# A change to a kernel

A Trainium2 kernel in raw Bass. Each change is traced through the code before it is run; then its result is given, and at the end why.

## The inputs

From the reference program:

~~~python
kernel_name = 'mk_gnn_resnorm_d4_gnn_r16_b4ee9a'
~~~

The reference program's inputs, by name, type and shape:

~~~text
x: float32 [6250, 128]
src: int32 [200000]
dst: int32 [200000]
edge_attr_3: float32 [200000, 3]
edge_weight1: float32 [200000, 1]
L0_gnn_t_emb: float32 [128]
L0_gnn_g1: float32 [128]
L0_gnn_bn1: float32 [128]
L0_gnn_W1: float32 [128, 128]
L0_gnn_b1: float32 [128]
L0_gnn_Wt1: float32 [128, 128]
L0_gnn_bt1: float32 [128]
L0_gnn_g2: float32 [128]
L0_gnn_bn2: float32 [128]
L0_gnn_W2: float32 [128, 128]
L0_gnn_b2: float32 [128]
L0_gnn_Wt2: float32 [128, 128]
L0_gnn_bt2: float32 [128]
L1_gnn_W: float32 [128, 128]
L1_gnn_att_src: float32 [4, 32]
L1_gnn_att_dst: float32 [4, 32]
L1_gnn_bias: float32 [128]
L2_gnn_Wq: float32 [128, 128]
L2_gnn_bq: float32 [128]
L2_gnn_Wk: float32 [128, 128]
L2_gnn_bk: float32 [128]
L2_gnn_Wv: float32 [128, 128]
L2_gnn_bv: float32 [128]
L2_gnn_We1: float32 [128, 1]
L2_gnn_be1: float32 [128]
L2_gnn_We2: float32 [8, 128]
L2_gnn_be2: float32 [8]
L2_gnn_Wo: float32 [128, 128]
L2_gnn_bo: float32 [128]
L2_gnn_ln_g: float32 [128]
L2_gnn_ln_b: float32 [128]
L3_gnn_W_msg: float32 [256, 128]
L3_gnn_b_msg: float32 [128]
L3_gnn_W_upd: float32 [256, 128]
L3_gnn_b_upd: float32 [128]
~~~

## The kernel

This version passes the check below. Parts that the changes do not touch are left out, as marked.

~~~python
import itertools
import math
from contextlib import ExitStack
import concourse.bass as bass
from concourse import mybir
F32 = mybir.dt.float32
BF16 = mybir.dt.bfloat16
I32 = mybir.dt.int32
ALU = mybir.AluOpType
ACT = mybir.ActivationFunctionType
AX = mybir.AxisListType
P = 128
N = 6250
C = 128
E = 200000
# ... lines 16 to 20 left out
EP = 125
EC = E // EP
G = 2
# ... lines 24 to 29 left out
BODY = 16
HALF = BODY // 2
QUARTER = BODY // 4
QUARTERS = BODY // QUARTER
GB = BODY // G
# ... lines 35 to 37 left out
T = NG * G
IT = T // BODY
# ... lines 40 to 44 left out
assert NB % BC == 0 and EP * EC == E and EC % BODY == 0 and T % P == 0
# ... lines 46 to 54 left out
class Link:
    def __init__(self, sem):
        self.sem, self.base, self.n, self.turn, self.per = sem, 0, 0, 0, 0
    def loop(self, turn, per):
        self.base += self.n
        self.turn, self.per, self.n = turn, per, 0
    def end(self, turns):
        assert self.n == self.per, (self.n, self.per)
        self.base += turns * self.per
        self.turn, self.per, self.n = 0, 0, 0
    def __call__(self, eng, ins):
        ins.then_inc(self.sem, 1)
        self.n += 1
        eng.wait_ge(self.sem, self.turn * self.per + self.base + self.n)
class Bufs:
    pass
def allocate(nc, ctx, a, out):
# ... lines 72 to 82 left out
    k.sem = phase_sem
# ... lines 84 to 94 left out
    k.ramp = sb("ramp", [P, P])
# ... lines 96 to 107 left out
    k.wide = k.acc[:, 0:BODY * 2 * C].rearrange("p (m c) -> p m c", c=2 * C)
    k.maxa = sb("maxa", [P, NB * H1])
    k.idx = sb("idx", [P, T + BODY], I32)
    k.loc = sb("loc", [P, T + G])
    k.cut = sb("cut", [P, T])
    k.block_of = {"dst": sb("block_dst", [1, NG + 1], I32), "src": sb("block_src", [1, NG + 1], I32)}
    k.big = sb("big", [P, T * H2])
    sizes = (BODY * A2, BODY * P, 2 * G * P, 4 * G * C)
    room = sb("room", [P, sum(sizes)])
    ends = [sum(sizes[:m + 1]) for m in range(4)]
    k.gat = room[:, 0:ends[0]].rearrange("p (m c) -> p m c", c=A2)
# ... lines 119 to 122 left out
    k.stage = sb("stage", [P, BODY], I32)
# ... lines 124 to 127 left out
    k.psum = [k.psum_pair[i // 2][:, i % 2 * 512:(i % 2 + 1) * 512] for i in range(8)]
    k.w = {n: sb("m_" + n, [P, C]) for n in MATS}
    k.top = {n: sb("t_" + n, [P, C]) for n in HALVES}
    k.bot = {n: sb("b_" + n, [P, C]) for n in HALVES}
    k.v = {n: sb("v_" + n, [P, C]) for n in VECS + ATTS}
    k.be2 = sb("be2", [P, H2])
    k.temb = sb("temb", [P, 1])
    k.be1 = sb("be1", [P, 1])
# ... lines 136 to 145 stand in the diff
    k.raw_s, k.raw_d = k.acc[0:EP, 0:EC].bitcast(I32), k.acc[0:EP, EC:2 * EC].bitcast(I32)
    k.shifted = k.acc[0:EP, 2 * EC:3 * EC].bitcast(I32)
    k.scan, k.posf = k.acc[0:EP, 3 * EC:4 * EC], k.acc[0:EP, 0:EC]
    lasting = lambda name: ctx.enter_context(nc.semaphore(name))
    k.gathered = [lasting(f"gathered{i}") for i in range(BODY)]
    k.gathered_base = 0
    k.const = lasting("const")
    k.passed = lasting("passed")
    return k
def load_phase(nc, k):
# ... lines 156 to 159 left out
    with nc.Block() as block:
        @block.sync
        def _(sp):
            count = [0]
            def load(dst, src):
                sp.dma_start(dst, src).then_inc(loaded, 16)
                count[0] += 16
            load(k.raw_s, a["src"].rearrange("(p c) -> p c", p=EP))
            load(k.raw_d, a["dst"].rearrange("(p c) -> p c", p=EP))
            load(k.w_f, a["edge_weight1"].rearrange("(p c) o -> p (c o)", p=EP))
# ... lines 170 to 185 left out
        def _(act):
            act.wait_ge(filled, 2)
            half = P * T // 2 // P
            rows = k.by_src_dram.rearrange("(p s r) f -> p s (r f)", p=P, s=2)
            for s in range(2):
                act.dma_start(rows[:, s, :], pattern[:, 0:half * 4]).then_inc(zero_done, 16)
            rows = k.by_dst_dram.rearrange("(p s r) f -> p s (r f)", p=P, s=2)
            for s in range(2):
                act.dma_start(rows[:, s, :], pattern[:, half * 4:half * 6]).then_inc(zero_done, 16)
            act.wait_ge(zero_done, 64)
        @block.gpsimd
        def _(pool):
            pool.iota(k.ramp_i[:, :], pattern=[[1, P]], base=0, channel_multiplier=0).then_inc(iotas, 1)
            pool.iota(k.idx[:, 0:NG], pattern=[[1, NG]], base=0, channel_multiplier=0).then_inc(iotas, 1)
            pool.iota(k.row_i[:, :], pattern=[[1, 1]], base=0, channel_multiplier=1).then_inc(iotas, 1)
        @block.vector
        def _(dve):
            half = P * T // 2 // P
            link(dve, dve.memset(pattern[:, 0:half * 6], 0.0))
            p4 = pattern[:, 0:half * 4].rearrange("p (r f) -> p r f", f=4)
            p2 = pattern[:, half * 4:half * 6].rearrange("p (r f) -> p r f", f=2)
            dve.memset(p4[:, :, 1:2], PAD).then_inc(filled, 1)
            dve.memset(p2[:, :, 1:2], PAD).then_inc(filled, 1)
            dve.memset(k.ones[:, :], 1.0)
            dve.wait_ge(iotas, 3)
            dve.tensor_copy(k.loc[:, 0:NG], k.idx[:, 0:NG])
            link(dve, dve.tensor_copy(k.ramp[:, :], k.ramp_i[:, :]))
            link(dve, dve.tensor_copy(k.row[:, :], k.row_i[:, :]))
            dve.tensor_scalar(k.ident[:, :], k.ramp[:, :], k.row[:, 0:1], None, ALU.is_equal)
            dve.tensor_scalar(k.below[:, :], k.ramp[:, :], k.row[:, 0:1], None, ALU.is_gt)
            dve.tensor_scalar(k.upto[:, :], k.ramp[:, :], k.row[:, 0:1], None, ALU.is_ge).then_inc(k.const, 1)
def fields_phase(nc, k):
    link = Link(k.sem("field_step"))
# ... lines 219 to 225 stand in the diff
                link(dve, dve.tensor_scalar(k.shifted, raw, P - 1, None, ALU.bitwise_and))
                link(dve, dve.tensor_copy(loc, k.shifted))
class Rank:
    def __init__(self, k, key):
        self.k, self.key = k, key
        self.counted, self.summed, self.rounded, self.ended, self.compared, self.tabled, self.tabled_read, \
            self.picked, self.merged = (k.sem(f"{key}_{s}") for s in (
                "counted", "summed", "rounded", "ended", "compared", "tabled", "tabled_read", "picked", "merged"))
        self.link = Link(k.sem(key + "_step"))
        self.spans = [(lo, min(lo + 512, EC)) for lo in range(0, EC, 512)]
        self.cnt = k.tmp[:, 0:NB]
        self.col_i, self.col = k.st[0:NB, 0, 0:1].bitcast(I32), k.st[0:NB, 0, 1:2]
        self.group = k.loc[0:NB, 0:NG]
        self.past = k.cut[0:NB, 0:NG]
    def tensor(self, pe):
        k, ps, cnt = self.k, self.k.psum, self.cnt
        pe.wait_ge(self.counted, 1)
        pe.matmul(ps[0][:, 0:NB], k.ones[0:EP, :], cnt[0:EP, :], start=True, stop=True)
        pe.matmul(ps[1][0:EP, 0:NB], k.below[0:EP, 0:EP], cnt[0:EP, :], start=True, stop=True)
        pe.matmul(ps[2][0:NB, 0:1], cnt[0:EP, :], k.ones[0:EP, 0:1], start=True, stop=True)\
# ... lines 246 to 253 left out
        def add(rows, start, stop):
            for m, (lo, up) in enumerate(self.spans):
                last = pe.matmul(ps[m][0:EP, 0:up - lo], k.ident[0:EP, 0:EP], rows[:, lo:up], start=start,
# ... lines 257 to 259 left out
        with pe.Fori(0, NB) as b:
# ... lines 261 to 263 left out
    def vector(self, dve):
        k, ps, link, cnt = self.k, self.k.psum, self.link, self.cnt
        hi = {"src": k.shi, "dst": k.dhi}[self.key]
# ... lines 267 to 270 left out
        with dve.Fori(0, NB) as b:
            link.loop(b, 1)
            link(dve, dve.tensor_scalar(k.mask, hi, k.ramp[0:EP, bass.ds(b, 1)], 0.0, ALU.is_equal,
                                        ALU.add, accum_out=cnt[0:EP, bass.ds(b, 1)]))
        link.end(NB)
        dve.sem_inc(self.counted, 1)
# ... lines 277 to 280 left out
        link(dve, dve.tensor_tensor_scan(pre[0:EP, :], tot[0:EP, :], k.zeros[:, 0:NB], 0.0, ALU.add, ALU.add))
        link(dve, dve.tensor_tensor(pre[0:EP, :], pre[0:EP, :], tot[0:EP, :], ALU.subtract))
        link(dve, dve.scalar_tensor_tensor(k.offs[0:EP, :], pre[0:EP, :], float(GE), ps[1][0:EP, 0:NB],
# ... lines 284 to 291 left out
        table = k.block_of[self.key]
# ... lines 293 to 296 left out
        with dve.Fori(0, NB) as b:
            link.loop(b, 2)
            link(dve, dve.tensor_scalar(k.mask, hi, k.ramp[0:EP, bass.ds(b, 1)], None, ALU.is_equal))
            link(dve, dve.tensor_tensor_scan(k.scan, k.mask, k.zeros, k.offs[0:EP, bass.ds(b, 1)],
                                             ALU.add, ALU.add))
            dve.wait_ge(self.merged, b + 1)
            dve.tensor_tensor(k.posf, k.scan, k.mask, ALU.mult).then_inc(self.picked, 1)
            dve.wait_ge(self.picked, b + 1)
        link.end(NB)
        dve.wait_ge(self.merged, NB + 2)
        for m, (lo, up) in enumerate(self.spans):
            link(dve, dve.tensor_copy(k.posf[:, lo:up], ps[m][0:EP, 0:up - lo]))
        slot = k.pos[self.key]
        link(dve, dve.tensor_scalar(slot, k.posf, -1.0, None, ALU.add))
        link(dve, dve.tensor_scalar(k.shifted, slot, 7, None, ALU.arith_shift_right))
        link(dve, dve.tensor_copy(k.scan, k.shifted))
        link(dve, dve.tensor_scalar(k.shifted, slot, P - 1, None, ALU.bitwise_and))
# ... lines 314 to 349 stand in the diff
        self.hot, self.taken, self.zeroed, self.summed = (k.sem("deg_" + n) for n in (
            "hot", "taken", "zeroed", "summed"))
        self.link = Link(k.sem("deg_step"))
        self.lo = k.wk[:, 0:G * C].bitcast(BF16).rearrange("p (r c) -> p r c", r=4)
        self.hi = k.wk[:, G * C:2 * G * C].bitcast(BF16).rearrange("p (r c) -> p r c", r=4)
        self.none = k.wk[:, 2 * G * C:3 * G * C].bitcast(BF16)[0:EP, 0:P]
        self.dest = k.psum[7][:, 0:NB]
    def vector(self, dve):
        k = self.k
        dve.memset(self.none, 0.0).then_inc(self.zeroed, 1)
# ... lines 360 to 366 stand in the diff
        dve.wait_ge(self.summed, 1)
        self.link(dve, dve.tensor_copy(k.deg[:, :], self.dest))
    def tensor(self, pe):
        pe.wait_ge(self.zeroed, 1)
        pe.matmul(self.dest, self.none, self.none[:, 0:NB], start=True, stop=False, skip_group_check=True)\
            .then_inc(self.taken, 4)
        with pe.Fori(0, EC // 4) as i:
            for r in range(4):
                pe.wait_ge(self.hot, i * 8 + 2 * (r + 1))
                pe.matmul(self.dest, self.lo[0:EP, r, :], self.hi[0:EP, r, 0:NB], start=False, stop=False,
# ... lines 377 to 379 left out
def rank_phase(nc, k):
    rank = Rank(k, "src")
# ... lines 382 to 384 left out
        def _(pe):
            pe.transpose(k.psum[7][:, 0:H2], k.we2[:, :], k.ident[0:H2, 0:H2]).then_inc(turned, 1)
            rank.tensor(pe)
        @block.vector
        def _(dve):
            dve.wait_ge(turned, 1)
            dve.tensor_copy(k.we2t[:, :], k.psum[7][:, 0:H2])
            rank.vector(dve)
def first_scatter_phase(nc, k):
    scatter, rank, degree = Scatter(k, "src"), Rank(k, "dst"), Degree(k)
    with nc.Block() as block:
# ... lines 396 to 409 stand in the diff
            degree.tensor(pe)
        @block.vector
        def _(dve):
            rank.vector(dve)
            degree.vector(dve)
def second_scatter_phase(nc, k):
    scatter = Scatter(k, "dst")
    loaded, turned, copied, rowed, halved, sined = (k.sem("cut_" + s) for s in (
# ... lines 418 to 421 left out
    rec = k.acc[:, 0:T * 4].rearrange("p (t f) -> p t f", f=4)
    w, hh = k.big[:, 0:T], k.big[:, T:2 * T]
    W = 4
    S = BODY // W
    wrow = k.acc[0:1, 0:2 * BODY * P].rearrange("o (r c) -> o r c", r=2)
    hid = k.acc[:, 2 * BODY * P:2 * BODY * P + 2 * W * P].rearrange("p (r c) -> p r c", r=2)
    bank, mix = (k.psum[2], k.psum[3]), (k.psum[4], k.psum[5])
    with nc.Block() as block:
        @block.gpsimd
        def _(pool):
            scatter.gpsimd(pool)
        @block.sync
        def _(sp):
            sp.dma_start(rec, k.by_src_dram.rearrange("(p t) f -> p t f", p=P)).then_inc(loaded, 16)
            for m in range(T // P):
                sp.wait_ge(copied, m + 1)
                sp.dma_start(k.w_rows_dram[m * P:(m + 1) * P, :], k.wk[:, m % 4 * P:(m % 4 + 1) * P])\
                    .then_inc(rowed, 16)
                sp.wait_ge(rowed, 16 * (m + 1))
            link_done = 10
            sp.wait_ge(link.sem, link_done)
            def fetch(i, r):
                sp.dma_start(wrow[:, r, :], k.w_rows_dram[bass.ds(i * BODY, BODY), :]
                             .rearrange("(o t) q -> o (t q)", o=1)).then_inc(fetched[r], 16)
            fetch(0, 0)
            fetch(1, 1)
            with sp.Fori(1, IT // 2) as i:
                for r in range(2):
                    sp.wait_ge(outer, i * (2 * S) + (r - 1) * S)
                    fetch(i * 2 + r, r)
        @block.tensor
        def _(pe):
            pe.wait_ge(loaded, 16)
            for m in range(T // P):
                if m >= 2:
                    pe.wait_ge(copied, m - 1)
                pe.transpose(k.psum[m % 2][:, 0:P], rec[:, m * P:(m + 1) * P, 2], k.ident[:, :])\
                    .then_inc(turned, 1)
            def body(i, first):
                for n in range(2 * S):
                    r, q = n // S, n % 2
                    if n % S == 0:
                        pe.wait_ge(fetched[r], i * 16 + 16)
                    if not first or n >= 2:
                        pe.wait_ge(hidden, i * (2 * S) + n - 1)
                    pe.matmul(bank[q][:, :], k.we1[:, :], wrow[:, r, n % S * W * P:(n % S + 1) * W * P],
                              start=True, stop=True).then_inc(outer, 1)
                    if not first or n >= 1:
                        mix_step(i, n - 1, first)
            def mix_step(i, n, first):
                pe.wait_ge(hidden, i * (2 * S) + n + 1)
                if not first or n >= 2:
                    pe.wait_ge(added, i * (2 * S) + n - 1)
                for t in range(W):
                    last = pe.matmul(mix[n % 2][:, t * H2:(t + 1) * H2], hid[:, n % 2, t * P:(t + 1) * P],
                                     k.we2t[:, :], start=True, stop=True)
                last.then_inc(mixed, 1)
            body(0, True)
            with pe.Fori(1, IT // 2) as i:
                body(i, False)
# ... lines 482 to 489 stand in the diff
                act.wait_ge(outer, i * (2 * S) + n + 1)
                if not first or n >= 2:
# ... lines 492 to 508 stand in the diff
            link(dve, dve.tensor_scalar(w, rec[:, :, 2], 0.5 / CUTOFF, None, ALU.mult))
            link(dve, dve.tensor_scalar(hh, w, ROUND, -ROUND, ALU.add, ALU.add))
            link(dve, dve.tensor_tensor(w, w, hh, ALU.subtract))
            link(dve, dve.tensor_scalar(hh, w, -1.0, None, ALU.mult))
            link(dve, dve.tensor_tensor(w, w, hh, ALU.max))
            link(dve, dve.tensor_scalar(w, w, -2.0 * math.pi, 0.5 * math.pi, ALU.mult, ALU.add))
            dve.tensor_scalar(w, w, 1.5707963, -1.5707963, ALU.min, ALU.max).then_inc(halved, 1)
            neg = k.loc[:, 0:T]
            link(dve, dve.tensor_scalar(neg, rec[:, :, 1], float(P), NEG, ALU.is_ge, ALU.mult))
            dve.wait_ge(sined, 1)
            link(dve, dve.tensor_scalar(w, w, 0.5, 0.5, ALU.mult, ALU.add))
            link(dve, dve.scalar_tensor_tensor(k.cut[:, :], rec[:, :, 2], CUTOFF, w, ALU.is_lt, ALU.mult))
# ... lines 521 to 527 left out
            dve.sem_inc(link.sem, 1)
            b2 = k.be2[:, :].unsqueeze(1).to_broadcast([P, W, H2])
            with dve.Fori(0, IT // 2) as i:
                for n in range(2 * S):
                    dve.wait_ge(mixed, i * (2 * S) + n + 1)
                    dve.tensor_tensor(
                        k.big[:, bass.ds((i * (2 * S) + n) * (W * H2), W * H2)]
# ... lines 535 to 538 left out
            lg = k.big[:, :].rearrange("p (t h) -> p t h", h=H2)
            dve.tensor_tensor(lg, lg, neg.unsqueeze(2).to_broadcast([P, T, H2]), ALU.add)
def prepare_phase(nc, k):
# ... lines 542 to 544 left out
    turn = ("L2_gnn_Wq", "L2_gnn_Wk", "L2_gnn_Wv", "L2_gnn_Wo")
    temb_rep = k.wk[:, 0:C]
    x_clear, x_loaded = k.sem("x_clear"), k.sem("x_loaded")
    with nc.Block() as block:
        @block.sync
        def _(sp):
            sp.dma_start(k.x[:, 0:NB - 1, :], k.a["x"][0:(NB - 1) * P, :].rearrange("(b p) c -> p b c", p=P))\
                .then_inc(x_loaded, 16)
            sp.wait_ge(x_clear, 1)
            sp.dma_start(k.x[0:REM, NB - 1, :], k.a["x"][(NB - 1) * P:N, :]).then_inc(x_loaded, 16)
            sp.wait_ge(x_loaded, 32)
        @block.tensor
        def _(pe):
            for m, n in enumerate(turn):
                last = pe.transpose(k.psum[0][:, m * C:(m + 1) * C], k.w[n][:, :], k.ident[:, :])
            last.then_inc(turned, 1)
            pe.wait_ge(spread, 1)
            pe.matmul(k.psum[2][:, 0:C], temb_rep, k.w["L0_gnn_Wt1"][:, :], start=True, stop=True)
            pe.matmul(k.psum[2][:, C:2 * C], temb_rep, k.w["L0_gnn_Wt2"][:, :], start=True, stop=True)\
                .then_inc(summed, 1)
        @block.scalar
        def _(act):
            act.wait_ge(plus_one, 1)
            act.activation(k.dinv[:, :], k.dinv[:, :], ACT.Sqrt).then_inc(rooted, 1)
        @block.vector
        def _(dve):
            dve.memset(k.x[:, NB - 1, :], 0.0).then_inc(x_clear, 1)
            dve.tensor_scalar(k.dinv[:, :], k.deg[:, :], 1.0, None, ALU.add).then_inc(plus_one, 1)
            dve.tensor_scalar(temb_rep, k.ones[:, :], k.temb[:, 0:1], None, ALU.mult).then_inc(spread, 1)
            dve.wait_ge(turned, 1)
            for m, n in enumerate(turn):
                dve.tensor_copy(k.w[n][:, :], k.psum[0][:, m * C:(m + 1) * C])
            dve.wait_ge(rooted, 1)
            link(dve, dve.reciprocal(k.dinv[:, :], k.dinv[:, :]))
            dve.wait_ge(summed, 1)
            for m, (b, bt) in enumerate((("L0_gnn_b1", "L0_gnn_bt1"), ("L0_gnn_b2", "L0_gnn_bt2"))):
                link(dve, dve.tensor_tensor(k.v[b][:, :], k.v[b][:, :], k.v[bt][:, :], ALU.add))
                link(dve, dve.tensor_tensor(k.v[b][:, :], k.v[b][:, :], k.psum[2][:, m * C:(m + 1) * C],
                                            ALU.add))
def lists_phase(nc, k, which):
    loaded = k.sem("lists_loaded")
    full = {"dst": 2, "src": 4}[which]
    source = {"dst": k.by_dst_dram, "src": k.by_src_dram}[which]
    rec = k.acc[:, 0:T * full].rearrange("p (t f) -> p t f", f=full)
    with nc.Block() as block:
        @block.sync
        def _(sp):
            sp.dma_start(rec, source.rearrange("(p t) f -> p t f", p=P)).then_inc(loaded, 16)
        @block.vector
        def _(dve):
            dve.wait_ge(loaded, 16)
            dve.tensor_copy(k.idx[:, 0:T], rec[:, :, 0])
            dve.memset(k.idx[:, T:T + BODY], 0)
            dve.tensor_copy(k.loc[:, 0:T], rec[:, :, 1])
            dve.memset(k.loc[:, T:T + G], PAD)
def pass_phase(nc, k, name, which, table, row, kind):
    n = name + "_"
    staged, hot, turned, copied, looked, scored, weighed, ready, ready_too, matched, reduced, added = (
        k.sem(n + s) for s in ("staged", "hot", "turned", "copied", "looked", "scored", "weighed", "ready",
# ... lines 604 to 608 left out
    from_lists = kind in ("value", "gat")
    if not from_lists:
        k.gathered_base += 16 * IT
    keeps = {"logit": (k.value_rows_dram, C, 2 * C), "max": (k.head_rows_dram, 0, A1)}.get(kind)
    kept_rows, kept_width = {"value": (k.value_rows_dram, C), "gat": (k.head_rows_dram, A1)}.get(kind, (None, 0))
    kept = [k.sem(f"{n}kept{q}") for q in range(QUARTERS)]
    loaded = [k.sem(f"{n}loaded{q}") for q in range(QUARTERS)]
    far = k.wide if kind == "logit" else k.gat
    width = {"sum": C, "gat": A1, "value": A2, "max": 0, "logit": 0}[kind]
    looks = {"gat": 2 * H1, "logit": C}.get(kind, 0)
    near = {"gat": k.nodev[:, :, :].rearrange("p b c -> p (b c)"),
# ... lines 620 to 628 left out
    def turns(eng, stages):
        for j in range(GB):
            for lag, stage in stages:
                if j >= lag:
                    stage(j - lag, 0, j - lag)
        with eng.Fori(1, IT) as i:
            for j in range(GB):
                for lag, stage in stages:
                    stage(i * GB + j - lag, i, j - lag)
        for j in range(max(lag for lag, _ in stages)):
            for lag, stage in stages:
                if j < lag:
                    stage(NG + j - lag, IT, j - lag)
# ... lines 642 to 644 left out
    def arrived(eng, i, j):
# ... lines 646 to 648 left out
        for t in range(G):
            eng.wait_ge(k.gathered[(G * j + t) % BODY], i * 16 + base + (16 if j >= 0 else 0))
# ... lines 651 to 653 left out
    with nc.Block() as block:
        def load_quarter(sp, i, q):
            columns = bass.ds((i * BODY + q * QUARTER) * kept_width, QUARTER * kept_width)
            sp.dma_start(k.gat[:, q * QUARTER:(q + 1) * QUARTER, 0:kept_width],
                         kept_rows[:, columns].rearrange("p (m c) -> p m c", c=kept_width))\
                .then_inc(loaded[q], 16)
        if from_lists:
            @block.sync
            def _(sp):
                for q in range(QUARTERS):
                    load_quarter(sp, 0, q)
                with sp.Fori(1, IT) as i:
                    for q in range(QUARTERS):
                        sp.wait_ge(matched, i * GB + (q + 1) * (QUARTER // G) - GB)
                        load_quarter(sp, i, q)
        if keeps:
            rows, lo, up = keeps
            @block.sync
            def _(sp):
                with sp.Fori(0, IT) as i:
                    for q in range(QUARTERS):
                        for m in range(q * QUARTER, (q + 1) * QUARTER):
                            sp.wait_ge(k.gathered[m], i * 16 + base + 16)
                        columns = bass.ds((i * BODY + q * QUARTER) * (up - lo), QUARTER * (up - lo))
                        sp.dma_start(rows[:, columns].rearrange("p (m c) -> p m c", c=up - lo),
                                     far[:, q * QUARTER:(q + 1) * QUARTER, lo:up]).then_inc(kept[q], 16)
                for q in range(QUARTERS):
                    sp.wait_ge(kept[q], IT * 16)
        @block.gpsimd
        def _(pool):
            def message(g, i, j):
                arrived(pool, i, j)
                pool.wait_ge(weighed, g + 1)
                rows = k.gat[:, ring(j):ring(j) + G, 0:C].rearrange("p t (h c) -> p t h c", h=H2)
                wts = k.gat[:, ring(j):ring(j) + G, C:C + H2].unsqueeze(3).to_broadcast([P, G, H2, D2])
                pool.tensor_tensor(rows, rows, wts, ALU.mult).then_inc(ready, 1)
            if kind == "value":
                turns(pool, [(0, message)])
                return
            if from_lists:
                return
            with pool.Fori(0, IT) as i:
                for q in range(QUARTERS):
                    pool.wait_ge(staged, i * QUARTERS + q + 1)
                    pool.sem_inc(k.passed, 1)
                    for m in range(q * QUARTER, (q + 1) * QUARTER):
                        pool.indirect_dma_start(
                            far[:, m, 0:row], None, table,
                            bass.IndirectOffsetOnAxis(k.stage[:, m:m + 1], axis=0)).then_inc(k.gathered[m], 16)
        @block.scalar
        def _(act):
            def stage_indices(g, i, j):
                if j % 2 == 0 or (isinstance(i, int) and i == IT):
# ... lines 707 to 710 left out
                act.activation(k.stage[:, ring(j - 1):ring(j - 1) + QUARTER],
                               k.idx[:, bass.ds(i * BODY + G * (j - 1 + GB), QUARTER)],
                               ACT.Copy).then_inc(staged, 1)
            def turn_hot(g, i, j):
                act.wait_ge(turned, g + 1)
                act.activation(k.hot_t[:, j % 2, :], tb[j % 2][:, 0:G * P], ACT.Copy).then_inc(copied, 1)
            def exp_scores(g, i, j):
                act.wait_ge(scored, g + 1)
                act.activation(k.gat[:, ring(j):ring(j) + G, C:A1], z[:, j % 2, :, :], ACT.Exp).then_inc(weighed, 1)
            def weights(g, i, j):
                wait(act, matched, g + 1 - GB)
                act.activation(k.gat[:, ring(j):ring(j) + G, C:A2],
                               k.big[:, bass.ds((i * BODY + G * j) * H2, G * H2)]
                               .rearrange("p (t h) -> p t h", h=H2), ACT.Copy).then_inc(weighed, 1)
            def diagonals(g, i, j):
                arrived(act, i, j)
                wait(act, matched, g + 1 - MAX_RING)
                for t in range(G):
                    for hd in range(H1):
                        if (t, hd) != (G - 1, H1 - 1):
                            last = act.activation(diag[:, j % MAX_RING, t, hd, :], k.ident[:, :], ACT.Copy,
                                                  scale=k.gat[:, ring(j) + t, C + hd:C + hd + 1])
                last.then_inc(ready, 1)
            for q in range(0 if from_lists else QUARTERS):
                act.activation(k.stage[:, q * QUARTER:(q + 1) * QUARTER],
                               k.idx[:, q * QUARTER:(q + 1) * QUARTER], ACT.Copy).then_inc(staged, 1)
            turns(act, {"sum": [(2, stage_indices)],
                        "max": [(0, diagonals), (3, stage_indices)],
                        "gat": [(3, exp_scores), (0, turn_hot)],
# ... lines 740 to 742 left out
        def _(pe):
            def turn(g, i, j):
# ... lines 745 to 750 left out
            def look(g, i, j):
                b = pe.value_load(blocks[0:1, bass.ds(g, 1)], min_val=0, max_val=NB - 1)
                pe.wait_ge(copied, g + 1)
                wait(pe, scored, g - 1)
                for t in range(G):
                    last = pe.matmul(vb[j % 2][:, t * looks:(t + 1) * looks],
                                     k.hot_t[:, j % 2, t * P:(t + 1) * P], near[:, bass.ds(b * looks, looks)],
                                     start=True, stop=True)
                last.then_inc(looked, 1)
            def multiply(g, i, j):
# ... lines 761 to 771 left out
                for t in range(G):
# ... lines 773 to 776 left out
                    else:
                        last = pe.matmul(agg[j % SUM_RING][:, 0:width], oh, k.gat[:, ring(j) + t, 0:width],
                                         start=(t == 0), stop=(t == G - 1))
                last.then_inc(matched, 1)
            turns(pe, {"gat": [(5, multiply), (2, look), (0, turn)],
                       "logit": [(2, look), (0, turn)],
                       "value": [(1, multiply)]}.get(kind, [(0, multiply)]))
        @block.vector
        def _(dve):
            def make_hot(g, i, j):
                for t in range(G):
                    last = dve.tensor_scalar(k.oneh[:, ring(j) + t, :], k.ramp[:, :],
                                             k.loc[:, bass.ds(i * BODY + G * j + t, 1)], None, ALU.is_equal)
                last.then_inc(hot, 1)
            def add(g, i, j):
                b = dve.value_load(blocks[0:1, bass.ds(g, 1)], min_val=0, max_val=NB - 1)
                dve.wait_ge(matched, g + 1)
                wait(dve, added, g)
                mine = k.acc[:, bass.ds(b * width, width)]
                dve.tensor_tensor(mine, mine, agg[j % SUM_RING][:, 0:width], ALU.add).then_inc(added, 1)
            def diagonal(g, i, j):
                arrived(dve, i, j)
                wait(dve, matched, g + 1 - MAX_RING)
                dve.tensor_scalar(diag[:, j % MAX_RING, G - 1, H1 - 1, :], k.ident[:, :],
                                  k.gat[:, ring(j) + G - 1, A1 - 1:A1], None, ALU.mult).then_inc(ready_too, 1)
# ... lines 802 to 806 left out
            def take_peaks(g, i, j):
                b = dve.value_load(blocks[0:1, bass.ds(g, 1)], min_val=0, max_val=NB - 1)
                dve.wait_ge(reduced, g + 1)
                wait(dve, added, g)
                mine = k.maxa[:, bass.ds(b * H1, H1)]
# ... lines 812 to 814 left out
            def sum_scores(g, i, j):
# ... lines 816 to 818 left out
                dve.tensor_tensor(sums, k.gat[:, ring(j):ring(j) + G, C:A1], endpoint_values(j)[:, :, 0:H1],
# ... lines 820 to 831 left out
            def message(g, i, j):
                dve.wait_ge(weighed, g + 1)
                rows = k.gat[:, ring(j):ring(j) + G, 0:C].rearrange("p t (h c) -> p t h c", h=H1)
                wts = k.gat[:, ring(j):ring(j) + G, C:C + H1].unsqueeze(3).to_broadcast([P, G, H1, D1])
# ... lines 836 to 847 left out
            def scale_logits(g, i, j):
                mine = qk[:, j % 2, :]
                dve.wait_ge(scored, g + 1)
                dve.scalar_tensor_tensor(mine, mine, 1.0 / math.sqrt(D2),
                                         k.big[:, bass.ds((i * BODY + G * j) * H2, G * H2)],
                                         ALU.mult, ALU.add).then_inc(scaled, 1)
            def cut_logits(g, i, j):
                dve.wait_ge(scaled, g + 1)
                for t in range(G):
                    at = i * BODY + G * j + t
                    last = dve.tensor_scalar(k.big[:, bass.ds(at * H2, H2)], qk[:, j % 2, t * H2:(t + 1) * H2],
                                             k.cut[:, bass.ds(at, 1)], None, ALU.mult)
# ... lines 860 to 864 left out
            turns(dve, {
                "sum": [(0, make_hot), (2, add)],
                "max": [(2, reduce_peaks), (0, make_hot), (0, diagonal), (2, take_peaks)],
                "gat": [(3, sum_scores), (4, message), (3, lean_scores), (0, make_hot), (3, lower_scores), (6, add),
# ... lines 869 to 872 left out
class Chunk:
# ... lines 874 to 884 left out
    def ask(self, dve, i, n, per):
        dve.wait_ge(self.given, i * per + n)
    def norm(self, dve, i, n, per, src, dst):
        k, link, st = self.k, self.link, self.k.st
        for b in range(BC):
            last = dve.bn_stats(st[:, b, 0:6], src[:, b, :])
        link(dve, last)
        dve.sem_inc(k.passed, 1)
# ... lines 893 to 896 left out
        self.ask(dve, i, n, per)
        link(dve, dve.reciprocal(st[:, :, 10], st[:, :, 9]))
        for b in range(BC):
            last = dve.tensor_scalar(dst[:, b, :], src[:, b, :], st[:, b, 6:7], st[:, b, 10:11],
# ... lines 901 to 904 left out
def by_blocks(tensor, i):
    return tensor[:, bass.ds(i * BC, BC), :]
# ... lines 907 to 910 left out
def dense_phase(nc, k, name, before, after, mats, jobs, stores=()):
    c = Chunk(nc, k, name)
    link = c.link
    with nc.Block() as block:
        @block.vector
        def _(dve):
            with dve.Fori(0, NCH) as i:
                link.loop(i, before.links + after.links)
                before(c, dve, i)
                if mats:
                    dve.wait_ge(c.product, i + 1)
                after(c, dve, i)
            link.end(NCH)
        @block.scalar
        def _(act):
            with act.Fori(0, NCH) as i:
                for n, job in enumerate(jobs):
                    if job == "turn":
                        act.wait_ge(c.turned, i + 1)
                        for bank, lo, up in halves():
                            last = act.activation(c.yt[:, lo:up, :], k.psum[bank][:, 0:(up - lo) * C]
                                                  .rearrange("p (b c) -> p b c", c=C), ACT.Copy)
                        last.then_inc(c.copied, 1)
                    else:
                        m = len([q for q in jobs[:n + 1] if q != "turn"])
                        act.wait_ge(c.asked, i * len([q for q in jobs if q != "turn"]) + m)
                        job(c, act).then_inc(c.given, 1)
        if mats:
            @block.tensor
            def _(pe):
                with pe.Fori(0, NCH) as i:
                    pe.wait_ge(c.rows_ready, i + 1)
                    for bank, lo, up in halves():
                        for b in range(lo, up):
                            last = pe.transpose(k.psum[bank][:, (b - lo) * C:(b - lo + 1) * C], c.y[:, b, :],
                                                k.ident[:, :])
                    last.then_inc(c.turned, 1)
                    pe.wait_ge(c.copied, i + 1)
                    for m, mat in enumerate(mats):
                        for bank, lo, up in halves():
                            for b in range(lo, up):
                                last = pe.matmul(k.psum[2 + 2 * m + bank][:, (b - lo) * C:(b - lo + 1) * C],
                                                 c.yt[:, b, :], mat[:, :], start=True, stop=True)
                    last.then_inc(c.product, 1)
        if stores:
            @block.sync
            def _(sp):
                sp.sem_inc(c.room, 1)
                with sp.Fori(0, NCH) as i:
                    sp.wait_ge(c.to_store, i + 1)
                    for table, rows in stores:
                        sp.dma_start(table.rearrange("(b p) c -> p b c", p=P)[:, bass.ds(i * BC, BC), :], rows(c))\
                            .then_inc(c.stored, 16)
                    sp.wait_ge(c.stored, i * (16 * len(stores)) + 16 * len(stores))
                    sp.sem_inc(c.room, 1)
# ... lines 966 to 977 left out
    before.links = 5
    return before, gcn_out(k)
def gcn_out(k):
    def after(c, dve, i):
# ... lines 982 to 985 left out
        inv = k.dinv[:, bass.ds(i * BC, BC)].unsqueeze(2).to_broadcast([P, BC, C])
        dve.tensor_tensor(c.o, h, inv, ALU.mult).then_inc(c.to_store, 1)
    after.links = 1
    return after
def gcn_sum(k, c, dve, i, bias):
    link = c.link
    inv = k.dinv[:, bass.ds(i * BC, BC)].unsqueeze(2).to_broadcast([P, BC, C])
    link(dve, dve.tensor_tensor(c.s, by_blocks(k.h, i), inv, ALU.mult))
    acc = k.acc[:, bass.ds(i * (BC * C), BC * C)].rearrange("p (b c) -> p b c", c=C)
# ... lines 995 to 1005 left out
    before.links = 8
# ... lines 1007 to 1016 left out
    before.links = 9
# ... lines 1018 to 1025 left out
    after.links = 5
    return before, after
def extreme_phase(nc, k, name, src, width, use):
# ... lines 1029 to 1033 left out
    with nc.Block() as block:
        @block.vector
        def _(dve):
            src(dve, link, part)
            dve.sem_inc(ready, 1)
            dve.wait_ge(turned, 1)
            link(dve, dve.tensor_reduce(top, k.psum[0][0:width, 0:P], AX.X, ALU.max))
            dve.tensor_scalar(diag, k.ident[0:width, 0:width], top, None, ALU.mult).then_inc(diagonal, 1)
            dve.wait_ge(spread, 1)
            link(dve, dve.tensor_copy(k.tmp[:, 0:width], k.psum[1][:, 0:width]))
            use(dve, link)
        @block.tensor
        def _(pe):
            pe.wait_ge(ready, 1)
            pe.transpose(k.psum[0][0:width, 0:P], part, k.ident[:, :]).then_inc(turned, 1)
            pe.wait_ge(diagonal, 1)
            pe.matmul(k.psum[1][:, 0:width], k.ones[0:width, :], diag, start=True, stop=True)\
                .then_inc(spread, 1)
def shift_phase(nc, k):
    stored, to_store, room = k.sem("shift_stored"), k.sem("shift_to_store"), k.sem("shift_room")
    def src(dve, link, part):
# ... lines 1055 to 1061 left out
    extreme_phase(nc, k, "low", src, H1, use)
    with nc.Block() as block:
        @block.sync
        def _(sp):
            rows = k.tab_h_dram.rearrange("(b p) c -> p b c", p=P)
            with nc.allow_non_contiguous_dma(reason="four floats beside each row"):
                sp.dma_start(k.tab_a_dram.rearrange("(b p) c -> p b c", p=P), k.asrc[:, :, :])\
                    .then_inc(stored, 16)
                sp.dma_start(rows[:, :, 0:C], k.h[:, :, :]).then_inc(stored, 16)
                sp.dma_start(rows[:, :, C:A1], k.asrc[:, :, :]).then_inc(stored, 16)
            sp.wait_ge(stored, 48)
# ... lines 1073 to 1085 left out
        def _(dve):
            link(dve, dve.tensor_tensor(maxa, maxa, d, ALU.add))
            leaky(dve, link, m, maxa, tmp)
            link(dve, dve.tensor_tensor(tmp2, k.asrc[:, :, :], d, ALU.add))
            leaky(dve, link, maxa, tmp2, tmp)
            dve.tensor_tensor(maxa, maxa, m, ALU.subtract).then_inc(asked, 1)
        @block.scalar
        def _(act):
            act.wait_ge(asked, 1)
            act.activation(maxa, maxa, ACT.Exp).then_inc(given, 1)
            act.wait_ge(given, 1)
def stage_gat_out(k):
    def tanh_job(c, act):
        return act.activation(c.s, c.s, ACT.Tanh)
    def before(c, dve, i):
        link = c.link
        acc = k.acc[:, bass.ds(i * (BC * A1), BC * A1)].rearrange("p (b c) -> p b c", c=A1)
        own = k.maxa[:, bass.ds(i * (BC * H1), BC * H1)].rearrange("p (b h) -> p b h", h=H1)
# ... lines 1104 to 1118 left out
    before.links = 11
# ... lines 1120 to 1126 left out
    after.links = 2
    return before, after, tanh_job
def softmax_phase(nc, k):
    lg = k.big[:, :].rearrange("p (t h) -> p t h", h=H2)
    def src(dve, link, part):
        link(dve, dve.tensor_reduce(part, k.big[:, :].rearrange("p (t h) -> p h t", h=H2), AX.X, ALU.max))
# ... lines 1133 to 1135 left out
    extreme_phase(nc, k, "top", src, H2, use)
    done = k.sem("exp_done")
    with nc.Block() as block:
        @block.scalar
        def _(act):
            act.activation(k.big[:, :], k.big[:, :], ACT.Exp).then_inc(done, 1)
            act.wait_ge(done, 1)
def stage_attention_out(k):
    def before(c, dve, i):
        link = c.link
        acc = k.acc[:, bass.ds(i * (BC * A2), BC * A2)].rearrange("p (b c) -> p b c", c=A2)
# ... lines 1147 to 1151 left out
    before.links = 2
# ... lines 1153 to 1164 left out
    after.links = 13
    return before, after
def stage_message_mid(k):
    def before(c, dve, i):
        copy(dve, c.y, by_blocks(k.x, i)).then_inc(c.rows_ready, 1)
    before.links = 0
    def after(c, dve, i):
        link = c.link
        link(dve, dve.tensor_tensor(c.s, product(k, 0), c.bc(k.v["L3_gnn_b_msg"][:, :]), ALU.add))
        times = k.deg[:, bass.ds(i * BC, BC)].unsqueeze(2).to_broadcast([P, BC, C])
        link(dve, dve.tensor_tensor(by_blocks(k.h, i), c.s, times, ALU.mult))
        part = k.big[:, bass.ds(i * (BC * C), BC * C)].rearrange("p (b c) -> p b c", c=C)
        link(dve, dve.tensor_tensor(part, product(k, 1), c.bc(k.v["L3_gnn_b_upd"][:, :]), ALU.add))
        link(dve, dve.tensor_tensor(part, part, by_blocks(k.x, i), ALU.add))
    after.links = 4
    return before, after
def stage_message_sum(k):
    def before(c, dve, i):
        acc = k.acc[:, bass.ds(i * (BC * C), BC * C)].rearrange("p (b c) -> p b c", c=C)
        copy(dve, c.y, acc).then_inc(c.rows_ready, 1)
    before.links = 0
    def after(c, dve, i):
        c.link(dve, dve.tensor_tensor(by_blocks(k.h, i), by_blocks(k.h, i), product(k, 0), ALU.add))
    after.links = 1
    return before, after
def stage_message_out(k):
    def before(c, dve, i):
        copy(dve, c.y, by_blocks(k.h, i)).then_inc(c.rows_ready, 1)
    before.links = 0
    def after(c, dve, i):
        link = c.link
        part = k.big[:, bass.ds(i * (BC * C), BC * C)].rearrange("p (b c) -> p b c", c=C)
        link(dve, dve.tensor_tensor(c.s, part, product(k, 0), ALU.add))
        c.norm(dve, i, 1, 1, c.s, by_blocks(k.x, i))
    after.links = 5
# ... lines 1200 to 1204 left out
        def _(sp):
            sp.dma_start(k.out[0:(NB - 1) * P, :].rearrange("(b p) c -> p b c", p=P), k.x[:, 0:NB - 1, :])\
                .then_inc(stored, 16)
            sp.dma_start(k.out[(NB - 1) * P:N, :], k.x[0:REM, NB - 1, :]).then_inc(stored, 16)
            sp.wait_ge(stored, 32)
def build(nc, a, out):
    with ExitStack() as ctx:
# ... lines 1212 to 1223 left out
        run(lists_phase, "dst")
        run(dense_phase, "gcn_in", *stage_gcn_in(k), [k.w["L0_gnn_W1"]], [sqrt_job, "turn"],
            [(k.tab_dram, lambda c: c.o)])
        run(pass_phase, "gcn1", "dst", k.tab_dram, C, "sum")
        run(dense_phase, "gcn_mid", *stage_gcn_mid(k), [k.w["L0_gnn_W2"]], [silu_job, sqrt_job, "turn"],
            [(k.tab_dram, lambda c: c.o)])
        run(pass_phase, "gcn2", "dst", k.tab_dram, C, "sum")
        run(dense_phase, "gcn_out", *stage_gcn_out(k), [k.w["L1_gnn_W"]], [silu_job, sqrt_job, "turn"])
        run(shift_phase)
        run(pass_phase, "gat_max", "dst", k.tab_h_dram, A1, "max")
        run(gat_maximum_phase)
        run(pass_phase, "gat", "dst", None, A1, "gat")
        before, after, tanh_job = stage_gat_out(k)
        run(dense_phase, "gat_out", before, after, [k.w[n] for n in ("L2_gnn_Wq", "L2_gnn_Wk", "L2_gnn_Wv")],
            [tanh_job, sqrt_job, "turn"], [(k.tab_kv_dram[:, 0:C], lambda c: c.o), (k.tab_kv_dram[:, C:2 * C], lambda c: c.s)])
        run(lists_phase, "src")
        run(pass_phase, "logit", "src", k.tab_kv_dram, 2 * C, "logit")
        run(softmax_phase)
        run(pass_phase, "value", "src", None, C, "value")
        run(dense_phase, "att_out", *stage_attention_out(k), [k.w["L2_gnn_Wo"]], ["turn", sqrt_job, sqrt_job],
            [(k.tab_dram, lambda c: c.o)])
        run(lists_phase, "dst")
        run(dense_phase, "msg_mid", *stage_message_mid(k), [k.bot["L3_gnn_W_msg"], k.top["L3_gnn_W_upd"]],
            ["turn"])
        run(pass_phase, "msg", "dst", k.tab_dram, C, "sum")
        run(dense_phase, "msg_sum", *stage_message_sum(k), [k.top["L3_gnn_W_msg"]], ["turn"])
        run(dense_phase, "msg_out", *stage_message_out(k), [k.bot["L3_gnn_W_upd"]], ["turn", sqrt_job])
        run(store_phase)
INPUTS = ("x", "src", "dst", "edge_weight1") + MATS + HALVES + VECS + ATTS + (
# ... lines 1253 to 1266 left out
~~~

## The check

Each version is built for the chip and then run in the instruction-level simulator with its race detector on. The run must end, and the outputs must be finite and agree with the reference within bounds. A version can fail by a data race, a semaphore race, a deadlock, NaN or inf, wrong values, a read of memory that it has not written, or a refusal by the build. The simulator fills memory that was never written with NaN and refuses most reads of bytes that still belong to an earlier tile.

## Change 1, to the kernel above

~~~diff
--- before.py
+++ after.py
@@ -136,10 +136,11 @@
     k.we1 = sb("we1", [1, P])
     k.we2 = sb("we2", [H2, P])
     k.we2t = sb("we2t", [P, H2])
-    f = [k.big[0:EP, i * EC:(i + 1) * EC] for i in range(6)]
-    k.dst_f, k.w_f, k.sloc, k.shi, k.dhi, k.mask = f
+    k.src_rec = k.big[0:EP, 0:4 * EC].rearrange("p (t f) -> p t f", f=4)
+    k.shi, k.dhi, k.mask = (k.big[0:EP, i * EC:(i + 1) * EC] for i in range(4, 7))
     xx = k.x[:, :, :].rearrange("p b c -> p (b c)")
-    k.src_f, k.dloc = xx[0:EP, 0:EC], xx[0:EP, EC:2 * EC]
+    k.dst_rec = xx[0:EP, 0:2 * EC].rearrange("p (t f) -> p t f", f=2)
+    k.w_f = xx[0:EP, 2 * EC:3 * EC]
     hh = k.h[:, :, :].rearrange("p b c -> p (b c)")
     k.zeros = hh[0:EP, 0:EC]
     k.pos = {"src": hh[0:EP, EC:2 * EC].bitcast(I32), "dst": hh[0:EP, 2 * EC:3 * EC].bitcast(I32)}
@@ -219,7 +220,10 @@
     with nc.Block() as block:
         @block.vector
         def _(dve):
-            for raw, full, loc, hi in ((k.raw_s, k.src_f, k.sloc, k.shi), (k.raw_d, k.dst_f, k.dloc, k.dhi)):
+            dve.tensor_copy(k.src_rec[:, :, 2], k.w_f)
+            dve.memset(k.src_rec[:, :, 3], 0.0)
+            for raw, full, loc, hi in ((k.raw_s, k.dst_rec[:, :, 0], k.src_rec[:, :, 1], k.shi),
+                                       (k.raw_d, k.src_rec[:, :, 0], k.dst_rec[:, :, 1], k.dhi)):
                 dve.tensor_copy(full, raw)
                 link(dve, dve.tensor_scalar(k.shifted, raw, 7, None, ALU.arith_shift_right))
                 link(dve, dve.tensor_copy(hi, k.shifted))
@@ -314,36 +318,23 @@
         link(dve, dve.tensor_copy(k.posf, k.shifted))
         link(dve, dve.scalar_tensor_tensor(slot, k.posf, float(T), k.scan, ALU.mult, ALU.add))
 class Scatter:
+    SETS = 3
     def __init__(self, k, key):
         self.k = k
-        self.staged, self.scattered = k.sem("staged"), [k.sem(f"scattered{h}") for h in range(2)]
-        self.fields = {"src": (k.dst_f, k.sloc, k.w_f), "dst": (k.src_f, k.dloc)}[key]
+        self.scattered = [k.sem(f"scattered{r}") for r in range(self.SETS)]
         self.target = {"src": k.by_src_dram, "dst": k.by_dst_dram}[key]
-        self.rec = k.gat[:, :, 0:len(self.fields) + len(self.fields) % 2]
+        self.rec = {"src": k.src_rec, "dst": k.dst_rec}[key]
         self.slots = k.pos[key]
-        self.per = len(self.fields) + 1
-    def clear(self, act):
-        if len(self.fields) % 2:
-            act.activation(self.rec[0:EP, :, len(self.fields)], self.fields[0][:, 0:BODY], ACT.Copy)
-    def stage(self, act, i, h, first=False):
-        if not first:
-            act.wait_ge(self.scattered[h], i * (16 * HALF))
-        at, to = bass.ds(i * BODY + h * HALF, HALF), slice(h * HALF, (h + 1) * HALF)
-        act.activation(self.k.stage[0:EP, to], self.slots[:, at], ACT.Copy).then_inc(self.staged, 1)
-        for m, field in enumerate(self.fields):
-            act.activation(self.rec[0:EP, to, m], field[:, at], ACT.Copy).then_inc(self.staged, 1)
     def gpsimd(self, pool):
-        k, turns = self.k, EC // BODY
-        with pool.Fori(0, turns) as i:
-            for h in range(2):
-                pool.wait_ge(self.staged, i * (2 * self.per) + self.per * (h + 1))
-                pool.sem_inc(k.passed, 1)
-                for m in range(h * HALF, (h + 1) * HALF):
-                    pool.indirect_dma_start(
-                        self.target, bass.IndirectOffsetOnAxis(k.stage[0:EP, m:m + 1], axis=0),
-                        self.rec[0:EP, m, :], None).then_inc(self.scattered[h], 16)
-        for h in range(2):
-            pool.wait_ge(self.scattered[h], turns * 16 * HALF)
+        for t in range(EC):
+            turn, r = divmod(t // HALF, self.SETS)
+            if t % HALF == 0 and turn:
+                pool.wait_ge(self.scattered[r], turn * HALF * 16)
+            pool.indirect_dma_start(
+                self.target, bass.IndirectOffsetOnAxis(self.slots[:, t:t + 1], axis=0),
+                self.rec[:, t, :], None).then_inc(self.scattered[r], 16)
+        for r in range(self.SETS):
+            pool.wait_ge(self.scattered[r], (EC // HALF - r + self.SETS - 1) // self.SETS * HALF * 16)
 class Degree:
     def __init__(self, k):
         self.k = k
@@ -360,7 +351,7 @@
         with dve.Fori(0, EC // 4) as i:
             for r in range(4):
                 dve.wait_ge(self.taken, i * 4 + r + 1)
-                dve.tensor_scalar(self.lo[0:EP, r, :], k.ramp[0:EP, :], k.dloc[:, bass.ds(i * 4 + r, 1)], None,
+                dve.tensor_scalar(self.lo[0:EP, r, :], k.ramp[0:EP, :], k.dst_rec[:, bass.ds(i * 4 + r, 1), 1], None,
                                   ALU.is_equal).then_inc(self.hot, 1)
                 dve.tensor_scalar(self.hi[0:EP, r, 0:NB], k.ramp[0:EP, 0:NB], k.dhi[:, bass.ds(i * 4 + r, 1)],
                                   None, ALU.is_equal).then_inc(self.hot, 1)
@@ -396,14 +387,6 @@
         @block.gpsimd
         def _(pool):
             scatter.gpsimd(pool)
-        @block.scalar
-        def _(act):
-            scatter.clear(act)
-            for h in range(2):
-                scatter.stage(act, 0, h, first=True)
-            with act.Fori(1, EC // BODY) as i:
-                for h in range(2):
-                    scatter.stage(act, i, h)
         @block.tensor
         def _(pe):
             rank.tensor(pe)
@@ -482,8 +465,6 @@
             mix_step(IT // 2 - 1, 2 * S - 1, False)
         @block.scalar
         def _(act):
-            for h in range(2):
-                scatter.stage(act, 0, h, first=True)
             act.wait_ge(halved, 1)
             act.activation(w, w, ACT.Sin).then_inc(sined, 1)
             def silu(i, n, first):
@@ -492,17 +473,12 @@
                     act.wait_ge(mixed, i * (2 * S) + n - 1)
                 act.activation(hid[:, n % 2, :], bank[n % 2][:, :], ACT.Silu, bias=k.be1[:, 0:1])\
                     .then_inc(hidden, 1)
-            def body(i, first, stage=True):
+            def body(i, first):
                 for n in range(2 * S):
                     silu(i, n, first)
-                    if n % 2 and stage and not (first and n < 4):
-                        scatter.stage(act, i * 2 + n // 4, n // 2 % 2)
             body(0, True)
-            turns = EC // BODY // 2
-            with act.Fori(1, turns) as i:
+            with act.Fori(1, IT // 2) as i:
                 body(i, False)
-            with act.Fori(turns, IT // 2) as i:
-                body(i, False, stage=False)
         @block.vector
         def _(dve):
             dve.wait_ge(loaded, 16)
~~~

### Trace

1. Hunks in order.
   - allocate: `k.src_rec` becomes big[0:125, 0:6400] as [t,4]; `shi`, `dhi`, `mask` move to big columns 6400-11200; `k.dst_rec` is x[0:125, 0:3200] as [t,2]; `k.w_f` moves to x columns 3200-4800.
   - fields_phase: writes go straight into record columns; column 2 is a copy of `w_f`, column 3 a zero memset.
   - Scatter: staging is removed; three semaphores; 1600 unrolled indirect DMAs read `k.pos` and the records directly.
   - Degree: its scalar operand becomes `k.dst_rec[:, bass.ds(i * 4 + r, 1), 1]`.
   - first_scatter_phase: the ScalarE block goes.
   - second_scatter_phase: the staging calls go and the two ScalarE loops merge into one.

2. Sizes. EC = 200000/125 = 1600. Does big reach column 11200? The old sixth slice needed 9600 columns of `T * H2`. T must be a multiple of 128 and hold 200000 edges, so T is at least 1664 (1563 rounded up). With T = 1664, 9600 needs H2 at least 6; H2 divides C = 128 as heads of width D2, so H2 is 8 or more and big has at least 13312 columns. The exact constants are left out, but 11200 fits that reading. x holds 49*128 = 6272 columns; 4800 fits. No tile is added.

3. Who writes `w_f` under its new address? `load(k.w_f, a["edge_weight1"]...)` in load_phase, before fields_phase, on the same path as `raw_s`, which fields_phase also reads without its own wait. Could `pattern`, memset and DMA-read in the same block, lie in x columns 3200-4800? Its definition is among lines 156 to 159, left out. `pattern` spans 6*T/2 columns, 4992 at T = 1664, so it would meet `w_f` if it were x from column 0. No printed line places it there; this stays an unresolved risk and not a finding.

4. fields_phase by hand. First the copy of `w_f` to column 2 and the memset of column 3. Then with raw_s: dst_rec column 0 = src, shifted = src>>7, linked, shi, linked, shifted = src&127, linked, src_rec column 1 = local src, linked. Then raw_d: src_rec column 0 = dst, dhi, dst_rec column 1 = local dst. The old fields were src: (dst, sloc, w) and dst: (src, dloc); the column order agrees.
   - All four columns of src_rec and both of dst_rec are written for all 1600 t on 125 partitions, so the DMAs read no unwritten bytes.
   - Are unlinked writes to interleaved columns flagged? They touch distinct words, and nothing reads them in this block. `k.shifted` is rewritten only after `link` has waited for the copy that read it.
   - Column 3 formerly held a copy of field values; the printed readers use `rec[:, :, 2]`, `rec[:, :, 1]` and `rec[:, :, 0]` only, so zero is harmless.

5. Scatter counts. g = t//8 runs 0..199, `turn, r = divmod(g, 3)`.
   - t=0, 8, 16: turn 0, no wait; 24 DMAs issued, 8 on each semaphore.
   - t=24: turn 1, r 0, wait 1*8*16 = 128; exactly eight DMAs have raised scattered[0] so far, so the full sum means all landed.
   - g=100: turn 33, r 1, wait 4224; groups 1,4,...,97 are 33 groups, 33*128 = 4224.
   - g=199: turn 66, r 1, wait 8448 from 66 groups.
   - Final waits: r=0 (200+2)//3 = 67, groups 0..198 by three: 67. r=1 201//3 = 67, groups 1..199: 67. r=2 200//3 = 66, groups 2..197: 66.
   
   Could a partial completion of a later DMA meet a wait? The Trainium skill's DMA page warns that two DMAs sharing a semaphore can fill each other's counts. Here each wait asks for everything issued on that semaphore, and no further DMA on it is issued until the wait passes, so only one set of increments can meet it.

6. Removed waits. Staging had waits on `scattered[h]` before rewriting `k.stage` and gat; both buffers are no longer written here, so nothing is left to protect. `staged` ordered offsets before the DMA; now the offsets are `k.pos["src"]`, finished in rank_phase, and `k.pos["dst"]`, finished by `rank.vector` in first_scatter_phase, each an earlier block. `pool.sem_inc(k.passed, 1)` also goes; no printed line waits on `passed`, and the new pool waits inside the loop over `t` only pace the queue.

7. Neighbours while the DMAs fly.
   - First scatter reads big 0-6400 and h 1600-3200. Concurrent `Rank(k, "dst")` writes mask (big 9600-11200), scan, posf and shifted (acc), and `k.pos["dst"]` (h 3200-4800). Degree writes wk. Disjoint.
   - Second scatter reads x 0-3200 and h 3200-4800. VectorE there writes `w`, `hh` and lg in big, which overrun src_rec; but its DMAs were drained by the final waits of the phase before. The next printed writes to x start in prepare_phase.
   - The scatter destinations are distinct rows, as before; up to 24 in flight against 16 earlier. Each has 125 rows, about 3000 descriptor pairs over 16 engines, near 188 each. A ring entry is 16 bytes and the carveout is 16 KiB per partition, so this is modest.

8. Operand legality. The offset column `self.slots[:, t:t+1]` is int32 [125,1]; the source `self.rec[:, t, :]` is a contiguous run of 4 or 2 floats per partition, with the partition in dim 0. Degree's scalar is [125,1] at element 2*(4i+r)+1: i=0, r=0 gives 1; i=399, r=3 gives 3199, inside 3200. `hot` and `taken` counts are unchanged.

9. Merged ScalarE loop. Old: Fori(1,50) then Fori(50, IT//2); new: Fori(1, IT//2). The silu waits use i only, so `outer`, `mixed` and `hidden` follow the same sequence. First_scatter_phase leaves ScalarE idle, and no printed line of that block waits for a ScalarE increment once `staged` is gone.

10. Weighing. No fault follows from the printed lines. The riskiest new access is the `w_f` load into x during load_phase, since the place of `pattern` is unseen. The riskiest printed one is the direct record read in the second scatter, closed by `k.dst_rec = xx[0:EP, 0:2 * EC]...`, outside big. The forecast is a pass, with a data race in load_phase as the main alternative.

Verdict before the run: it passes the check (chance of passing: 80 in 100).

### Result

The version passed the check. It also gave the right result on a Trainium2 chip.

## Why change 1 passed

A near version failed with a semaphore race:

~~~text
SemaphoreRace: Pool (I-436) waits for semaphore $118 scattered_17 >= 128, which can be met by Pool (I-364) (incremented it to 16), Pool (I-367) (incremented it to 32), Pool (I-370) (incremented it to 48), Pool (I-373) (incremented it to 64), Pool (I-376) (incremented it to 80), Pool (I-379) (incremented it to 96), Pool (I-382) (incremented it to 112), Pool (I-385) (incremented it to 128) and also by Pool (I-412) (incremented it to 272), Pool (I-415) (incremented it to 288), Pool (I-418) (incremented it to 304), Pool (I-421) (incremented it to 320), Pool (I-424) (incremented it to 336), Pool (I-427) (incremented it to 352), Pool (I-430) (incremented it to 368), Pool (I-433) (incremented it to [cut]
~~~

From that version to this one:

~~~diff
--- before.py
+++ after.py
@@ -319,8 +319,8 @@
         link(dve, dve.scalar_tensor_tensor(slot, k.posf, float(T), k.scan, ALU.mult, ALU.add))
 class Scatter:
-    AHEAD = 16
+    SETS = 3
     def __init__(self, k, key):
         self.k = k
-        self.scattered = k.sem("scattered")
+        self.scattered = [k.sem(f"scattered{r}") for r in range(self.SETS)]
         self.target = {"src": k.by_src_dram, "dst": k.by_dst_dram}[key]
         self.rec = {"src": k.src_rec, "dst": k.dst_rec}[key]
@@ -328,10 +328,12 @@
     def gpsimd(self, pool):
         for t in range(EC):
-            if t % HALF == 0 and t > self.AHEAD:
-                pool.wait_ge(self.scattered, (t - self.AHEAD) * 16)
+            turn, r = divmod(t // HALF, self.SETS)
+            if t % HALF == 0 and turn:
+                pool.wait_ge(self.scattered[r], turn * HALF * 16)
             pool.indirect_dma_start(
                 self.target, bass.IndirectOffsetOnAxis(self.slots[:, t:t + 1], axis=0),
-                self.rec[:, t, :], None).then_inc(self.scattered, 16)
-        pool.wait_ge(self.scattered, EC * 16)
+                self.rec[:, t, :], None).then_inc(self.scattered[r], 16)
+        for r in range(self.SETS):
+            pool.wait_ge(self.scattered[r], (EC // HALF - r + self.SETS - 1) // self.SETS * HALF * 16)
 class Degree:
     def __init__(self, k):
~~~

The place most easily broken is the throttle in `Scatter.gpsimd`. Each turn waits `self.scattered[r] >= turn * HALF * 16` while the other two semaphores still have DMAs in flight. It holds because every DMA issued so far on `scattered[r]` is inside the waited value: at t = 24, eight DMAs give 128 on `scattered[0]`, and t = 8 to 23 count elsewhere. The last waits are 67, 67 and 66 groups of 128, all that was issued.

The near version used one semaphore. With `AHEAD = 16` its first wait comes at t = 24 and asks `(24 - 16) * 16` = 128, with 24 DMAs issued. That matches I-436. The first eight DMAs (I-364 to I-385) take the count to 128, and the third eight, from I-412 (272) to I-433, can meet it too.

The deciding rule is behind the message: with DMAs on one semaphore, a DMA's increment that a wait did not count must be ordered after the wait or after the increments that the wait counted. The Trainium skill's DMA page gives the ground: DMAs in flight that share a semaphore fill each other's counts. In the printed code neither the records nor the slots are rewritten in that loop, so the wait only paces the queue, and the near version's final `EC * 16` was a full count. Its effect on a chip is not run.

The trace in hindsight. The forecast was right. Step 5 decided it: it raised the partial-count question and closed it because each wait covers everything issued on its semaphore. Its numbers recount: 128, 4224 and 8448, and finals of 67, 67 and 66. Step 2 rested on left-out constants (T at least 1664, H2 at least 8), and step 3 left the place of `pattern` open. The pass settles for the checker that `k.mask` fits in `big` and that the moved `w_f` meets no race; the chip's right result is a run of its own.

To carry over. When staged DMAs become a long run throttled by semaphores, check that each wait equals the full count issued so far on its own semaphore, or that the increments beyond it are ordered after those it counts; a wait for the older part of one shared count can be met by later DMAs that are not so ordered.
